# A change to a kernel

A Trainium2 kernel in raw Bass. Each change is traced through the code before it is run; then its result is given, and at the end why.

## The inputs

From the reference program:

~~~python
kernel_name = 'mk_xattn_ffn_d1_seqx_r4_8b2873'
~~~

The reference program's inputs, by name, type and shape:

~~~text
x: float32 [32, 128, 256]
ctx_768: float32 [32, 128, 192]
L0_xattn_Wq: float32 [256, 256]
L0_xattn_bq: float32 [256]
L0_xattn_Wk: float32 [192, 256]
L0_xattn_bk: float32 [256]
L0_xattn_Wv: float32 [192, 256]
L0_xattn_bv: float32 [256]
L0_xattn_Wo: float32 [256, 256]
L0_xattn_bo: float32 [256]
L0_ffn_clip_x: float32 [1]
L0_ffn_clip_down: float32 [1]
L0_ffn_w_gate: float32 [704, 256]
L0_ffn_w_up: float32 [704, 256]
L0_ffn_w_down: float32 [256, 704]
~~~

## The kernel

This version passes the check below. Parts that the changes do not touch are left out, as marked.

~~~python
import math
from contextlib import ExitStack
import concourse.bass as bass
from concourse import mybir
F32 = mybir.dt.float32
BF16 = mybir.dt.bfloat16
I16 = mybir.dt.int16
ALU = mybir.AluOpType
ACT = mybir.ActivationFunctionType
AX = mybir.AxisListType
P = 128
B, S, C = 32, 128, 256
CK = 192
CK2 = CK - P
H, D = 16, 16
I = 704
M6 = 6
LASTM = I - 5 * P
KC = C // P
# ... lines 20 to 24 left out
ROUND = 12582912.0
G = 4
GT = G * P
NG = B // G
LATE = B - 1
BEGIN, END = -6, B - 1
class Ix:
    def __init__(self, c, i=None, n=B):
        self.c, self.i, self.n = c, i, n
    def __add__(self, k):
        return Ix(self.c + k, self.i, self.n)
    def __sub__(self, k):
        return self + -k
    @property
    def par(self):
        return self.c % 2
    def there(self):
        return self.i is not None or 0 <= self.c < self.n
    def count(self, per=1, more=1):
        k = per * self.c + more
        return k if self.i is None else self.i * (2 * per) + k
    def pair_count(self, per, more=0):
        k = per * (self.c // 2) + more
        return k if self.i is None else self.i * per + k
    def of(self, ap, width=1):
        if self.i is None:
            return ap[:, self.c * width:(self.c + 1) * width]
        return ap[:, bass.ds(self.i * (2 * width) + self.c * width, width)]
    def rows(self, dram, width=1, more=0, n=1):
        k = self.c * width + more
        return dram[k:k + n] if self.i is None else dram[bass.ds(self.i * (2 * width) + k, n)]
def wait(eng, sem, value):
    if not isinstance(value, int) or value > 0:
        eng.wait_ge(sem, value)
# ... lines 59 to 61 left out
def xattn_ffn(nc, x, ctxT, Wq, Wk, Wv, Wo, vectors, w_gate, w_up, w_down, consts, out):
    with ExitStack() as stack:
        def sb(name, shape, dt=F32):
            return stack.enter_context(nc.sbuf_tensor(name, shape, dt))
# ... lines 66 to 68 left out
            return stack.enter_context(nc.semaphore(name))
        X = sb("X", [P, B, C])
        consts_sb = sb("consts_sb", [P, P + 4])
# ... lines 72 to 77 stand in the diff
        ones = sb("ones", [P, P])
        vectors_sb = sb("vectors_sb", [P, 2 + KC + C])
        clip_sb = vectors_sb[:, 0:2]
        bq_sb = vectors_sb[:, 2:2 + KC]
        bo_sb = vectors_sb[:, 2 + KC:].rearrange("p (o c) -> p o c", o=1)
        clip_exp = sb("clip_exp", [P, 2])
        sigq = sb("sigq", [P, 2])
        minus_half = sb("minus_half", [P, 1])
# ... lines 86 to 95 left out
        round_sb = sb("round_sb", [P, 2])
# ... lines 97 to 101 left out
        HMAX = sb("HMAX", [P, M6, NG])
        HMAXS = sb("HMAXS", [P, M6, NG])
        spread_diag = sb("spread_diag", [P, P])
        ps_s = pb("ps_s", [P, 4, 512])
        ps_g = [pb(f"ps_g{k}", [P, 512]) for k in range(4)]
        BANK_A, BANK_B, BANK_C, BANK_D = ps_g
        ps_o = ps_s[:, 0, :]
        ps_up = (ps_s[:, 1, :], ps_s[:, 2, :], ps_s[:, 3, :])
# ... lines 110 to 118 stand in the diff
            "act_up act_h1 act_xqT "
            "pool_init pool_less1 pool_less2 pool_eps1 pool_rs1 pool_ka xh_done pool_bo pool_attn pool_eps2 pool_rs2 z_done "
            "pool_h pool_y "
            "pe_small pe_wT pe_xqT pe_gate pe_up pe_shared pe_y").split()}
        with ExitStack() as phase_a:
# ... lines 124 to 129 stand in the diff
            wo = sba("wo", [P, KC, C])
            stats1 = sba("stats1", [P, 6])
            stats2 = sba("stats2", [P, 6])
            mv1 = [sba(f"mv1_{k}", [P, 2]) for k in range(2)]
            mv2 = [sba(f"mv2_{k}", [P, 2]) for k in range(2)]
            vareps1 = sba("vareps1", [P, 1])
            vareps2 = sba("vareps2", [P, 1])
            less1 = sba("less1", [P, 1])
            less2 = sba("less2", [P, 1])
            rstd1 = sba("rstd1", [P, 1])
            rstd2 = sba("rstd2", [P, 1])
# ... lines 141 to 151 stand in the diff
            rc = sba("rc", [P, H])
            attn = sba("attn", [P, H, D])
            attnT = sba("attnT", [P, KC, P])
            wg_f = sba("wg_f", [P, M6, C])
            wu_f = sba("wu_f", [P, M6, C])
            wg_i = sba("wg_i", [P, M6, C], I16)
            wu_i = sba("wu_i", [P, M6, C], I16)
            wg_q = sba("wg_q", [P, M6, C], BF16)
# ... lines 160 to 172 left out
        h16 = [sb(f"h16{k}", [P, 5, GT], I16) for k in range(2)]
        h165 = sb("h165", [P, GT], I16)
        hq = [sb(f"hq{k}", [P, 5, GT], BF16) for k in range(2)]
        hq5 = sb("hq5", [P, GT], BF16)
# ... lines 177 to 185 stand in the diff
            return 8 * (j // 2) + 2 * w + j % 2
        block = stack.enter_context(nc.Block())
        def gate_or_up_load(eng, w_dram, w_sb, landed):
# ... lines 189 to 193 left out
        def down_load(eng):
            wd = w_down.rearrange("(k p) i -> p k i", p=P)
            eng.dma_start(wd_f[:, :, 0:I], wd).then_inc(s["wd_in"], 16)
            eng.dma_start(wd_f[:, :, I:I + LASTM], wd[:, :, 5 * P:I]).then_inc(s["wd_in"], 16)
        WEIGHT_CHUNKS = [[(kind, m) for m in ms] for kind in range(3) for ms in ((0, 1, 2, 3), (4, 5))]
        def turned(n):
            bank, emptied, count = ((BANK_XT, "dve_max", B), (BANK_SPARE, "dve_max", B),
# ... lines 201 to 212 stand in the diff
        STRIPS = [bank[:, :] for bank in ps_g]
        GP = [(1, 3, 4)] * (NG - 1) + [(1, 3)]
        def up_read(i):
# ... lines 216 to 227 left out
        def group(ap, g):
            return ap[:, G * g:G * (g + 1), :]
        def spread_max(eng, nth):
# ... lines 231 to 238 stand in the diff
                wait(eng, s[f"x{b.par}_in"], (b - 2).pair_count(16, 16))
                eng.dma_start(b.of(X), b.rows(x).rearrange("o t c -> t o c")).then_inc(s[f"x{b.par}_in"], 16)
            def load_wo():
                rows = Wo.rearrange("(c k v e d) n -> c e v d k n", c=2, k=2, v=2, e=2)
                for c in range(2):
                    for e in range(2):
# ... lines 245 to 274 stand in the diff
            load_x(Ix(5))
            batch_steps(step)
            for g in range(NG):
                for half in range(2):
# ... lines 279 to 282 left out
                    at = G * g + 2 * half
                    eng.dma_start(out[at:at + 2].rearrange("o t c -> t o c"),
                                  y[g % 2][half][:, :, :]).then_inc(s[f"out{g % 2}_done"], 16)
            for t in range(2):
                eng.wait_ge(s["dve_res"], NG + 1 + t)
                eng.dma_start(out[B - 2 + t], y[(NG - 1) % 2][1][:, t, :]).then_inc(s[f"out{(NG - 1) % 2}_done"], 16)
# ... lines 289 to 291 left out
        def _(eng):
            def keep_busy(bank, stationary, moving, times):
                for _ in range(times):
                    eng.matmul(bank[:, :], stationary, moving, start=True, stop=True)
            eng.wait_ge(s["pool_init"], 2)
# ... lines 297 to 303 stand in the diff
                while True:
                    at -= 1
                    if at < 0:
                        at, step = len(chain) - 1, step - 1
                        if step.i is None and step.c < BEGIN:
                            return
                    _, offset, emptied, per, nth = chain[at]
                    before = step + offset
# ... lines 312 to 331 stand in the diff
                    return
                tenant(b, "Q", "C")
                if n.i is None and n.c == 0:
                    eng.wait_ge(s["wq_in"], 16)
                wait(eng, s["act_xt"], n.count())
                for c in range(KC):
                    for k in range(KC):
# ... lines 339 to 354 stand in the diff
                    return
                wait(eng, s["xh_done"], n.count())
                for c in range(KC):
                    mm = eng.transpose(bank[:, c * P:(c + 1) * P], xh[n.par][:, c * P:(c + 1) * P], ident[:, :])
                mm.then_inc(s["pe_xt"], 1)
            def project_out(m, bank=BANK_WO):
                if not m.there():
                    return
                if m.i is None and m.c == 0:
                    eng.wait_ge(s["wo_in"], 128)
                wait(eng, s["dve_at"], m.count())
                for k in range(KC):
                    mm = eng.matmul(bank[:, 0:C], attnT[:, k, :], wo[:, k, :],
                                    start=(k == 0), stop=(k == KC - 1))
                mm.then_inc(s["pe_wo"], 1)
# ... lines 370 to 387 stand in the diff
                if not b.there():
                    return
                wait(eng, s["dve_m"], b.count())
                for e in range(2):
                    at = (P + 16) * e
                    mm = eng.transpose(BANK_M[:, e * P:(e + 1) * P], shifts[:, at:at + P], ident[:, :])
                mm.then_inc(s["pe_m"], 1)
            def shifted_scores(b):
                if not b.there():
                    return
                wait(eng, s["pool_ka"], b.count())
                wait(eng, s["dve_qa"], b.count())
# ... lines 400 to 403 left out
                for c in range(KC):
                    for e in range(2):
                        for w, bank in enumerate(STRIPS):
                            rows, j = slice(32 * w, 32 * w + 32), 2 * c + e
                            mm = eng.matmul(bank[:, j * P:(j + 1) * P], ka[b.par][rows, c, e, :], qa[rows, c, e, :],
                                            start=True, stop=True)
                mm.then_inc(s["pe_st"], 1)
            def weigh(b):
# ... lines 412 to 414 left out
                tenant(b, "PV", "A")
                wait(eng, s["act_v"], m.count())
                wait(eng, s["pool_clip"], m.count())
                wait(eng, s["dve_clip"], m.count())
                weigh_tiles(m, range(4), BANK_A[:, :]).then_inc(s["pe_pv"], 1)
            def weigh_tiles(m, tiles, bank):
# ... lines 421 to 427 stand in the diff
            def turn_weights(n):
                kind = WEIGHT_CHUNKS[n][0][0]
                eng.wait_ge(s["dve_wq"], kind + 1)
                bank, emptied, count = turned(n)
                eng.wait_ge(s[emptied], count)
                for at, (kind, m) in enumerate(WEIGHT_CHUNKS[n]):
                    for k in range(KC):
                        src = wd_q[:, k, m * P:(m + 1) * P] if kind == 2 \
                            else (wg_q, wu_q)[kind][:, m, k * P:(k + 1) * P]
                        mm = eng.transpose(bank[:, (at * KC + k) * P:(at * KC + k + 1) * P], src, ident_bf[:, :])
                mm.then_inc(s["pe_wT"], 1)
            def spread_down_scale():
                eng.wait_ge(s["dve_wscale"], 4)
                for k in range(KC):
                    mm = eng.matmul(ps_t[1][:, k * P:(k + 1) * P], ones[:, :], down_diag[:, k, :],
                                    start=True, stop=True)
                mm.then_inc(s["pe_small"], 1)
# ... lines 445 to 466 stand in the diff
                turn_shifts(b)
                project_out(b - 3)
                turn_weights(0)
                turn_weights(1)
                shifted_scores(b)
                eng.wait_ge(s["pool_clip"], prev.count())
                eng.wait_ge(s["dve_clip"], prev.count())
                weigh_tiles(prev, range(4), BANK_M).then_inc(s["pe_pv"], 1)
# ... lines 475 to 478 left out
                eng.wait_ge(s["dve_clip"], b.count())
                weigh_tiles(b, (0, 1), BANK_A[:, :]).then_inc(s["pe_pv"], 1)
                eng.wait_ge(s["act_exp"], b.count(2, 2))
                weigh_tiles(b, (2, 3), BANK_B[:, :]).then_inc(s["pe_pv"], 1)
# ... lines 483 to 487 left out
                for k in range(KC):
                    eng.wait_ge(s["dve_at"], b.count(1, 1 + k))
                    mm = eng.matmul(BANK_XT[:, 0:C], late_attnT[:, k, :], wo[:, k, :],
# ... lines 491 to 500 left out
            def turn_x(g, tiles=range(G)):
                if g == NG:
                    return
                bank = (ps_o if g or tiles[0] == 0 else BANK_C[:, :]).bitcast(BF16)
# ... lines 505 to 508 left out
                for k in range(KC):
                    for t in tiles:
                        mm = eng.transpose(bank[:, k * GT + t * P:k * GT + (t + 1) * P],
# ... lines 512 to 527 left out
            def shared_gate_up(g):
# ... lines 529 to 531 left out
                for even_gate in (True, False):
                    for k in range(KC):
                        for half in range(2):
                            rows = slice(LASTM * half, LASTM * half + LASTM)
                            gates = (half == 0) == even_gate
                            mm = eng.matmul(ps_t[0 if gates else 1][rows, :], (wgT if gates else wuT)[:, k, cols],
# ... lines 538 to 559 left out
            for g in range(NG):
                rows = slice(LASTM * (g % 2), LASTM * (g % 2) + LASTM)
                for half in range(2):
                    eng.wait_ge(s["dve_hq"], half + 1 if g == 0 else g + 2)
                    wait(eng, s["dve_y"], 2 * (g - 2) + half + 1)
                    bank = ps_up[1 + half] if g % 2 else ps_gate[half]
                    for t in range(2):
                        tok = slice((2 * half + t) * P, (2 * half + t + 1) * P)
                        to = bank[:, t * C:(t + 1) * C]
                        if (g, half, t) == (NG - 1, 1, 1):
                            eng.wait_ge(s["dve_y"], 2 * NG - 3)
                            to = ps_gate[0][:, 0:C]
                        for m in range(5):
                            eng.matmul(to, hq[g % 2][:, m, tok], wdT[:, m, :], start=(m == 0), stop=False)
                        mm = eng.matmul(to, hq5[rows, tok], wdT[rows, 5, :], start=False, stop=True)
                        if t == 1 or (g, half) == (NG - 1, 1):
                            mm.then_inc(s["pe_y"], 1)
        @block.scalar
# ... lines 578 to 591 stand in the diff
                    wait(eng, s["pe_pv"], (b - 2).count())
                    eng.activation(pT[b.par][:, w, :], STRIPS[w], ACT.Relu, scale=-1.0).then_inc(s["act_neg"], 1)
            def exps(b, half):
                if b.there():
                    tiles = pT[b.par][:, 2 * half:2 * half + 2, :]
                    wait(eng, s["act_neg"], b.count(4, 2 * half + 2))
                    eng.activation(tiles, tiles, ACT.Exp, scale=-1.0).then_inc(s["act_exp"], 1)
            def halves(bank):
                return bank[:, 0:C].rearrange("p (k t) -> p k t", k=KC)
            def queries(n):
                wait(eng, s["pe_q"], n.count())
                if n.i is None and n.c == 0:
                    eng.wait_ge(s["vectors_in"], 16)
                wait(eng, s["dve_qa"], (n - 2).count())
                for k in range(KC):
# ... lines 607 to 626 stand in the diff
                wait(eng, s["pe_q"], (n - 1).count())
# ... lines 628 to 646 stand in the diff
            def scale_weights(kind, at):
                eng.wait_ge(s["dve_wscale"], kind + 1)
                src, dst = ((wg_f, wg_i), (wu_f, wu_i), (wd_f, wd_i))[kind]
                if kind == 2:
                    act = eng.activation(dst[:, at // 3, :], src[:, at // 3, :], ACT.Copy,
                                         scale=winv[:, kind, at // 3:at // 3 + 1])
                else:
                    for m in range(at, at + 3):
# ... lines 655 to 657 left out
            def copy_weights(n):
# ... lines 659 to 661 left out
                src = turned(n)[0][:, 0:chunks * C]
                if kind == 2:
                    dst, src = wdT[:, m:m + chunks, :], src.rearrange("p (m c) -> p m c", m=chunks)
# ... lines 665 to 730 left out
            for g in range(1, NG):
                wait(eng, s["dve_hq"], g if g > 1 else 0)
                for m in range(3 if g == 1 else 5):
                    act = eng.activation(h16[g % 2][:, m, :], Hb[:, g, m, :], ACT.Copy, scale=hs[:, m:m + 1])
                if g % 2 == 0:
                    eng.wait_ge(s["dve_hq"], g + 1)
                    act = eng.activation(h165[:, :], hidden(g, 5), ACT.Copy, scale=hs[:, 5:6])
                act.then_inc(s["act_h1"], 1)
# ... lines 739 to 754 stand in the diff
                    wait(eng, s["act_exp"], b.count(2, 1))
                    eng.tensor_scalar(tiles, tiles, 2.0, FLOOR, ALU.min, ALU.max).then_inc(s["pool_clip"], 1)
            def step(b):
                n, m = b + 3, b - 4
                if b.c < B:
                    clip(b - 1)
                own_n = n.there() and (n.i is not None or n.c > 0)
                own_m = m.there() and (m.i is not None or m.c < B - 2)
                if n.there():
                    wait(eng, s["dve_mv1"], n.count())
# ... lines 765 to 794 left out
                if own_n:
                    wait(eng, s["pe_xt"], (n - 2).count())
                    wait(eng, s["pool_rs1"], n.count())
                    wait(eng, s["pool_less1"], n.count(1, 0))
                    eng.tensor_scalar(xh[n.par][:, :], X[:, n.c, :], less1[:, 0:1], rstd1[:, 0:1],
                                      ALU.add, ALU.mult).then_inc(s["xh_done"], 1)
                if own_m:
                    wait(eng, s["pool_rs2"], m.count())
# ... lines 803 to 813 stand in the diff
                    spare_keys(b + 1)
            batch_steps(step)
            for b in range(LATE, B + 2):
                step(Ix(b))
            for m, vareps, rstd in ((B - 2, vareps2, rstd2), (B - 1, vareps1, rstd1)):
                eng.wait_ge(s["dve_mv2"], m + 1)
                eng.tensor_tensor(vareps[:, :], mv2[m % 2][:, 1:2], eps_sb[:, :], ALU.add).then_inc(s["pool_eps2"], 1)
# ... lines 821 to 824 left out
            for g in range(NG):
                for k, m in enumerate(GP[g]):
# ... lines 827 to 830 left out
                    eng.tensor_tensor(hidden(g, m), hidden(g, m), upc[k][:, :], ALU.mult).then_inc(s["pool_h"], 1)
            for g in range(NG - 1):
                eng.wait_ge(s["dve_y"], 2 * g + 1)
                yb = y[g % 2][0][:, :, :]
# ... lines 835 to 842 stand in the diff
                    eng.tensor_reduce(mx[:, :, :], ps_s[:, :, :].rearrange("p w (j t) -> p w j t", j=4),
                                      AX.X, ALU.max).then_inc(s["dve_max"], 1)
            def clamp_max(b):
                if b.there():
                    wait(eng, s["dve_max"], b.count())
                    wait(eng, s["pe_m"], (b - 1).count())
                    if b.i is None and b.c == 0:
                        eng.wait_ge(s["pool_init"], NINIT)
                    to = shifts[:, 16:].rearrange("p (e w r) -> p w r e", e=2, w=4)[:, :, 0:KC, :]
                    eng.tensor_scalar(to, mx[:, :, :].rearrange("p w (c e) -> p w c e", c=KC), CLAMP, LOW - CLAMP,
                                      ALU.min, ALU.max).then_inc(s["dve_m"], 1)
            def shifted_rows(b):
                if b.there():
# ... lines 856 to 860 left out
                    for e in range(2):
                        shift = BANK_M[:, e * P:(e + 1) * P].rearrange("p (o t) -> p o t", o=1).broadcast_to([P, KC, P])
                        rows = eng.scalar_tensor_tensor(out=qa[:, :, e, :], in0=qT[b.par][:, :, :],
# ... lines 864 to 870 left out
                    eng.tensor_scalar(tiles, tiles, FLOOR, None, ALU.max).then_inc(s["dve_clip"], 1)
            def clips(b):
                clip(b, 1)
            def chained(name):
                done = [0]
# ... lines 876 to 882 left out
            def weight_max(kind, m):
# ... lines 884 to 896 left out
                rows = KC if kind == 2 else M6
# ... lines 898 to 925 left out
            def step(b):
                m, n = b - 3, b + 4
                if (n - 1).there():
                    wait(eng, s["dve_st1"], (n - 1).count())
# ... lines 930 to 932 left out
                if (n - 1).there():
                    eng.bn_aggr(mv1[(n - 1).par][:, :], stats1[:, :]).then_inc(s["dve_mv1"], 1)
                    if n.i is None and n.c == 1:
                        eng.wait_ge(s["consts_in"], 16)
                        eng.tensor_tensor(evenodd[:, :], headmask[:, 0:2], headmask[:, 2:4], ALU.add) \
                           .then_inc(s["dve_init"], 1)
                        for e in range(2):
# ... lines 940 to 951 stand in the diff
                clamp_max(b)
                if (m - 1).there():
# ... lines 954 to 959 stand in the diff
                if m.there():
                    wait(eng, s["pe_wo"], m.count())
                    wait(eng, s["pool_bo"], m.count())
                    xb = m.of(X)
                    eng.tensor_tensor(xb, BANK_WO[:, 0:C].rearrange("p (o c) -> p o c", o=1), xb, ALU.add) \
                       .then_inc(s["dve_x1"], 1)
                clips(b - 1)
                turn_back(b - 2)
                if m.there():
                    wait(eng, s["dve_x1"], m.count())
                    wait(eng, s["dve_mv2"], (m - 1).count())
# ... lines 971 to 974 left out
                if m.there():
                    eng.bn_stats(stats2[:, :].rearrange("p (o c) -> p o c", o=1), m.of(X)).then_inc(s["dve_st2"], 1)
                if n.there():
                    eng.bn_stats(stats1[:, :].rearrange("p (o c) -> p o c", o=1), n.of(X)).then_inc(s["dve_st1"], 1)
            def whole_weights(n):
                eng.wait_ge(s["act_w16"], n + 1)
                src, dst = ((wg_i, wg_q), (wu_i, wu_q), (wd_i, wd_q))[n]
                eng.tensor_copy(dst[:, :, :], src[:, :, :]).then_inc(s["dve_wq"], 1)
            def steps(b):
                step(b)
                if b.i is None and b.c in MAXIMA:
                    for kind, chunk in MAXIMA[b.c]:
# ... lines 987 to 992 stand in the diff
                    small_step(eng.tensor_scalar(clip_exp[:, :], clip_exp[:, :], 1.0, None, ALU.add))
                    small_step(eng.reciprocal(sigq[:, :], clip_exp[:, :]))
                    small_step(eng.tensor_scalar(sigq[:, :], sigq[:, :], 1.0 / QMAX, None, ALU.mult))
            def residual(m, bank):
                wait(eng, s["pe_wo"], m.count())
                wait(eng, s["pool_bo"], m.count())
                xb = m.of(X)
                eng.tensor_tensor(xb, bank[:, 0:C].rearrange("p (o c) -> p o c", o=1), xb, ALU.add) \
                   .then_inc(s["dve_x1"], 1)
            def statistics(m):
                eng.wait_ge(s["dve_x1"], m.count())
                eng.wait_ge(s["dve_mv2"], (m - 1).count())
# ... lines 1005 to 1013 left out
            def last_batches():
# ... lines 1015 to 1034 left out
                for half in range(2):
                    heads, cols = slice(8 * half, 8 * half + 8), slice(C * half, C * half + C)
# ... lines 1037 to 1250 left out
~~~

## The check

Each version is built for the chip and then run in the instruction-level simulator with its race detector on. The run must end, and the outputs must be finite and agree with the reference within bounds. A version can fail by a data race, a semaphore race, a deadlock, NaN or inf, wrong values, a read of memory that it has not written, or a refusal by the build. The simulator fills memory that was never written with NaN and refuses most reads of bytes that still belong to an earlier tile.

## Change 1, to the kernel above

~~~diff
--- before.py
+++ after.py
@@ -72,6 +72,11 @@
         ident = consts_sb[:, 0:P]
         headmask = consts_sb[:, P:P + 4]
         evenodd = sb("evenodd", [P, 2])
+        bk_sb = sb("bk_sb", [P, KC])
+        evenodd_bk = sb("evenodd_bk", [P, KC, 2])
+        bv_sb = sb("bv_sb", [P, KC])
+        bv_wide = sb("bv_wide", [P, KC, P])
+        bo_all = sb("bo_all", [P, 1, C])
         own_rows = sb("own_rows", [P, 2])
         spare_row = sb("spare_row", [P, KC, 2])
         ident_bf = sb("ident_bf", [P, P], BF16)
@@ -110,9 +115,9 @@
         ps_gate = (BANK_A, BANK_B)
         ps_t = (BANK_C, BANK_D)
         s = {n: sem(n) for n in (
-            "consts_in vectors_in wk_in wq_in wv_in wo_in ctx0_in ctx1_in x0_in x1_in wg_in wu_in wd_in out0_done out1_done "
-            "pe_s pe_m pe_st pe_pv pe_k pe_xt pe_v pe_q pe_wo "
-            "dve_init dve_max dve_m dve_qa dve_clip dve_o dve_rc dve_at dve_divided dve_x1 dve_st1 dve_st2 dve_mv1 dve_mv2 "
+            "consts_in vectors_in wk_in wq_in wv_in wo_in bk_in bv_in ctx0_in ctx1_in x0_in x1_in wg_in wu_in wd_in out0_done out1_done "
+            "pe_bias pe_s pe_m pe_st pe_pv pe_k pe_xt pe_v pe_q pe_wo "
+            "dve_init dve_bv dve_bo dve_max dve_m dve_qa dve_clip dve_o dve_rc dve_at dve_divided dve_x1 dve_st1 dve_st2 dve_mv1 dve_mv2 "
             "dve_zmax dve_small dve_w dve_neg dve_wmax dve_wscale dve_wq dve_part dve_scales dve_xc dve_h dve_hs dve_hmax dve_h16 "
             "dve_hq dve_y dve_xr dve_xqT dve_res "
             "pool_clip act_exp act_neg act_km act_xt act_v act_q act_misc act_w16 act_wT act_xr act_silu act_silu5 "
@@ -124,6 +129,7 @@
             def sba(name, shape, dt=F32):
                 return phase_a.enter_context(nc.sbuf_tensor(name, shape, dt))
             ctx = [sba(f"ctx{k}", [P, 2, S]) for k in range(2)]
+            ctx_tail = [sba(f"ctx_tail{k}", [P, 2, S]) for k in range(2)]
             wq = sba("wq", [P, KC, C])
             wk = sba("wk", [P, 2, C])
             wv = sba("wv", [P, 2, C])
@@ -141,11 +147,12 @@
             xh = [sba(f"xh{k}", [P, C]) for k in range(2)]
             xhT = sba("xhT", [P, KC, S])
             qT = [sba(f"qT{k}", [P, KC, S]) for k in range(2)]
-            km = [sba(f"km{k}", [P, KC, 2, S]) for k in range(2)]
+            kms = [sba(f"kms{k}", [P, 2, KC, 2, S]) for k in range(2)]
+            km = [kms[k // 2][:, k % 2, :, :, :] for k in range(4)]
             ka = [sba(f"ka{k}", [P, KC, 2, S]) for k in range(2)]
             qa = sba("qa", [P, KC, 2, S])
             shifts = sba("shifts", [P, 2 * P + 16])
-            vaug = [sba(f"vaug{k}", [P, H, 32]) for k in range(2)]
+            vaug = [sba(f"vaug{k}", [P, H, 32]) for k in range(4)]
             mx = sba("mx", [P, 4, 4])
             pT = [sba(f"pT{k}", [P, 4, 512]) for k in range(2)]
             o32 = sba("o32", [P, H, 32])
@@ -177,9 +184,9 @@
         y = [[sb(f"y{k}{h}", [P, 2, C]) for h in range(2)] for k in range(2)]
         TENANTS = {
             "A": [("T0", 0, "act_neg", 4, 1), ("PV", -1, "dve_o", 1, 1)],
-            "B": [("T1", 0, "act_neg", 4, 2), ("K", 2, "act_km", 2, 2)],
+            "B": [("T1", 0, "act_neg", 4, 2), ("K", 3, "act_km", 2, 2)],
             "C": [("T2", 0, "act_neg", 4, 3), ("Q", 2, "act_q", 1, 1)],
-            "D": [("T3", 0, "act_neg", 4, 4), ("V", 1, "act_v", 1, 1)],
+            "D": [("T3", 0, "act_neg", 4, 4), ("V", 2, "act_v", 1, 1)],
         }
         BANK_M, BANK_XT, BANK_WO, BANK_SPARE = [ps_s[:, k, :] for k in range(4)]
         def head(w, j):
@@ -201,12 +208,12 @@
                                     (BANK_C[:, :], "dve_neg", 2), (BANK_D[:, :], "dve_neg", 2),
                                     (BANK_M, "dve_o", B - 1), (BANK_SPARE, "act_wT", 2))[n]
             return bank.bitcast(BF16), emptied, count
-        early = (LATE - 1) % 2
+        early, early_keys = (LATE - 1) % 2, (LATE - 1) % 4
         late_o = ka[early][:, :, :, :].rearrange("p c e t -> p (c e t)").rearrange("p (h r) -> p h r", h=H)
-        late_attn = km[early][:, 0, :, :].rearrange("p e t -> p (e t)").rearrange("p (h d) -> p h d", h=H)
-        late_attnT = km[early][:, 1, :, :]
+        late_attn = km[early_keys][:, 0, :, :].rearrange("p e t -> p (e t)").rearrange("p (h d) -> p h d", h=H)
+        late_attnT = km[early_keys][:, 1, :, :]
         late_rc = mx[:, :, :].rearrange("p w j -> p (w j)")
-        MAXIMA = {0: [(0, m) for m in range(6)], 1: [(1, 0), (1, 1)], 2: [(1, 2)], 3: [(1, 3)], 4: [(1, 4)], 5: [(1, 5)]}
+        MAXIMA = {0: [(0, m) for m in range(6)], 2: [(1, 0), (1, 1)], 3: [(1, 2)], 4: [(1, 3)], 5: [(1, 4)], 6: [(1, 5)]}
         MAXIMA.update({8 + m: [(2, m)] for m in range(6)})
         SCALED = {7: (0, 0), 8: (0, 3), 13: (1, 0), 14: (1, 3), 19: (2, 0), 26: (2, 3)}
         ROUNDED = {9: 0, 15: 1, 27: 2}
@@ -231,8 +238,10 @@
             eng.wait_ge(s["dve_part"], nth)
             eng.matmul(ps_o[:, 256:256 + P], ones[:, :], spread_diag[:, :], start=True, stop=True) \
                .then_inc(s["pe_small"], 1)
-        NINIT = 9
-        NCONST = 6
+        def keys_read(b):
+            return 4 * (b.c // 2) + 4
+        NINIT = 11
+        NCONST = 5
         @block.sync
         def _(eng):
             def load_x(b):
@@ -245,30 +254,42 @@
                         for v in range(2):
                             at = 64 * c + 32 * e + 16 * v
                             eng.dma_start(wo[at:at + 16, :, :], rows[c, e, v]).then_inc(s["wo_in"], 16)
-            def load_ctx(b):
-                wait(eng, s["pe_v"], (b - 2).count())
-                src = b.rows(ctxT)
-                eng.dma_start(ctx[b.par][:, 0:1, :], src[:, 0:P, :].rearrange("o c t -> c o t")) \
-                   .then_inc(s[f"ctx{b.par}_in"], 16)
-                eng.dma_start(ctx[b.par][0:CK2, 1:2, :], src[:, P:CK, :].rearrange("o c t -> c o t")) \
-                   .then_inc(s[f"ctx{b.par}_in"], 16)
+            def load_ctx(n):
+                k = n // 2
+                wait(eng, s["pe_v"], n - 2)
+                done = s[f"ctx{k % 2}_in"]
+                eng.dma_start(ctx[k % 2][:, :, :], ctxT[n:n + 2, 0:P, :].rearrange("b c t -> c b t")).then_inc(done, 16)
+                for half in (0, CK2):
+                    eng.dma_start(ctx_tail[k % 2][half:half + CK2, :, :],
+                                  ctxT[n:n + 2, P:CK, :].rearrange("b c t -> c b t")).then_inc(done, 16)
+            def load_bv():
+                cols = Wv[CK:CK + 1, :].rearrange("o (c k v e d) -> c e v d (o k)", c=2, k=2, v=2, e=2)
+                for c in range(2):
+                    for e in range(2):
+                        at = 64 * c + 32 * e
+                        for k in range(KC):
+                            eng.dma_start(bv_sb[at:at + 32, k:k + 1], cols[c, e][:, :, k:k + 1],
+                                          allow_slow_non_contiguous=True).then_inc(s["bv_in"], 16)
             def step(b):
                 if b.i is None and b.c < 0:
                     return
                 if (b + 6).there():
                     load_x(b + 6)
-                if (b + 2).there():
-                    load_ctx(b + 2)
+                if b.c % 2 == 0 and b.c + 4 < B:
+                    load_ctx(b.c + 4)
                 if b.i is None and b.c == 0:
+                    load_bv()
+                    load_wo()
+                if b.i is None and b.c == 1:
                     gate_or_up_load(eng, w_up, wu_f, "wu_in")
-                if b.i is None and b.c == 1:
-                    load_wo()
                 if b.i is None and b.c == 2:
                     down_load(eng)
             load_x(Ix(0))
-            load_ctx(Ix(0))
+            load_ctx(0)
+            eng.dma_start(bk_sb[:, :], Wk[CK:CK + 1, :].rearrange("o (k p) -> p (o k)", p=P),
+                          allow_slow_non_contiguous=True).then_inc(s["bk_in"], 16)
             load_x(Ix(1))
-            load_ctx(Ix(1))
+            load_ctx(2)
             for b in (2, 3, 4):
                 load_x(Ix(b))
             gate_or_up_load(eng, w_gate, wg_f, "wg_in")
@@ -297,7 +318,6 @@
             keep_busy(BANK_A, ones[:, :], vaug[0][:, :, :].rearrange("p h d -> p (h d)"), 2)
             keep_busy(BANK_A[:, 0:P], ones[:, :], ones[:, :], 1)
             eng.wait_ge(s["consts_in"], 16)
-            eng.wait_ge(s["dve_init"], 2)
             def tenant(b, name, bank):
                 chain = TENANTS[bank]
                 at, step = [t[0] for t in chain].index(name), b
@@ -312,20 +332,44 @@
                     if step.i is not None or before.there():
                         wait(eng, s[emptied], before.count(per, nth))
                         return
-            def project_keys(b):
-                n = b + 2
-                if not n.there():
-                    return
-                tenant(b, "K", "B")
-                if n.i is None and n.c == 0:
-                    eng.wait_ge(s["wk_in"], 32)
-                eng.wait_ge(s[f"ctx{n.par}_in"], n.pair_count(32, 32))
-                for c in range(KC):
-                    eng.matmul(BANK_B[:, c * P:(c + 1) * P], wk[:, 0, c * P:(c + 1) * P],
-                               ctx[n.par][:, 0, :], start=True, stop=False)
-                    mm = eng.matmul(BANK_B[:, c * P:(c + 1) * P], wk[0:CK2 + 1, 1, c * P:(c + 1) * P],
-                                    ctx[n.par][0:CK2 + 1, 1, :], start=False, stop=True)
-                mm.then_inc(s["pe_k"], 1)
+            def begin_keys(n, bank):
+                k, c = n.c // 2, n.c % 2
+                eng.wait_ge(s[f"ctx{k % 2}_in"], 48 * (k // 2) + 48)
+                eng.matmul(bank[:, 0:2 * S], wk[:, 0, c * P:(c + 1) * P], ctx[k % 2][:, :, :].rearrange("p b t -> p (b t)"),
+                           start=True, stop=False)
+            def end_keys(n, bank):
+                k, c = n.c // 2, n.c % 2
+                eng.matmul(bank[:, 0:2 * S], wk[CK2:P, 1, c * P:(c + 1) * P],
+                           ctx_tail[k % 2][CK2:P, :, :].rearrange("p b t -> p (b t)"),
+                           start=False, stop=True).then_inc(s["pe_k"], 1)
+            def begin_values(n, to):
+                eng.matmul(to, ctx[n.c // 2 % 2][:, n.par, :], wv[:, 0, :], start=True, stop=False)
+            def end_values(n, to):
+                eng.matmul(to, ctx_tail[n.c // 2 % 2][0:CK2, n.par, :], wv[0:CK2, 1, :],
+                           start=False, stop=True).then_inc(s["pe_v"], 1)
+            def first_keys():
+                eng.wait_ge(s["wk_in"], 32)
+                for n, bank in ((Ix(0), BANK_B), (Ix(1), BANK_D)):
+                    begin_keys(n, bank)
+                    end_keys(n, bank)
+            def project_keys_and_values(b):
+                keys, values = b + 3, b + 2
+                if keys.there():
+                    tenant(b, "K", "B")
+                    begin_keys(keys, BANK_B)
+                if values.there():
+                    tenant(b, "V", "D")
+                    begin_values(values, BANK_D[:, 0:C])
+                if keys.there():
+                    end_keys(keys, BANK_B)
+                if values.there():
+                    end_values(values, BANK_D[:, 0:C])
+            def spread_bias():
+                eng.wait_ge(s["wo_in"], 128)
+                eng.wait_ge(s["dve_bv"], 1)
+                for k in range(KC):
+                    mm = eng.matmul(BANK_SPARE[:, 0:C], bv_wide[:, k, :], wo[:, k, :], start=(k == 0), stop=(k == KC - 1))
+                mm.then_inc(s["pe_bias"], 1)
             def project_queries(b):
                 n = b + 2
                 if not n.there():
@@ -339,16 +383,6 @@
                         mm = eng.matmul(BANK_C[:, c * P:(c + 1) * P], wq[:, k, c * P:(c + 1) * P],
                                         xhT[:, k, :], start=(k == 0), stop=(k == KC - 1))
                 mm.then_inc(s["pe_q"], 1)
-            def project_values(b):
-                n = b + 1
-                if not n.there():
-                    return
-                tenant(b, "V", "D")
-                if n.i is None and n.c == 0:
-                    eng.wait_ge(s["wv_in"], 32)
-                eng.matmul(BANK_D[:, 0:C], ctx[n.par][:, 0, :], wv[:, 0, :], start=True, stop=False)
-                eng.matmul(BANK_D[:, 0:C], ctx[n.par][0:CK2 + 1, 1, :], wv[0:CK2 + 1, 1, :],
-                           start=False, stop=True).then_inc(s["pe_v"], 1)
             def turn_rows(b, bank=BANK_XT):
                 n = b + 2
                 if not n.there():
@@ -370,18 +404,20 @@
             def scores(b):
                 if not b.there():
                     return
-                wait(eng, s["act_km"], b.count(2, 2))
+                eng.wait_ge(s["act_km"], keys_read(b))
                 wait(eng, s["act_q"], b.count())
                 wait(eng, s["dve_qa"], (b - 1).count())
                 if (b + 1).there() and (b.i is not None or b.c > 0):
                     wait(eng, s["act_xt"], (b + 1).count())
                 if (b - 4).there():
                     wait(eng, s["dve_x1"], (b - 4).count())
+                if b.c > 2:
+                    eng.wait_ge(s["dve_bo"], 1)
                 for c in range(KC):
                     for w in range(4):
                         rows = slice(32 * w, 32 * w + 32)
                         mm = eng.matmul(ps_s[:, w, 2 * c * P:2 * (c + 1) * P], qT[b.par][rows, c, :],
-                                        km[b.par][rows, c, :, :].rearrange("p e t -> p (e t)"),
+                                        km[b.c % 4][rows, c, :, :].rearrange("p e t -> p (e t)"),
                                         start=True, stop=True)
                 mm.then_inc(s["pe_s"], 1)
             def turn_shifts(b):
@@ -421,7 +457,7 @@
                 strips = bank.rearrange("p (k n v t) -> p k v n t", k=2, n=4, v=2)
                 for w in tiles:
                     for j in range(4):
-                        mm = eng.matmul(strips[32 * j:32 * j + 32, w // 2, w % 2], vaug[m.par][:, head(w, j), :],
+                        mm = eng.matmul(strips[32 * j:32 * j + 32, w // 2, w % 2], vaug[m.c % 4][:, head(w, j), :],
                                         pT[m.par][:, w, j * P:(j + 1) * P].rearrange("p (n t) -> p n t", n=4),
                                         start=True, stop=True)
                 return mm
@@ -445,22 +481,35 @@
             def step(b):
                 if b.i is None and b.c == 0:
                     keep_busy(BANK_A, ones[:, :], wq[:, :, :].rearrange("p k c -> p (k c)"), 1)
-                if b.i is None and b.c == -1:
+                if b.c < -1:
+                    if b.c == -2:
+                        first_keys()
+                        turn_rows(b)
+                        project_queries(b)
+                    return
+                if b.c == -1:
                     scores(b + 1)
-                    project_keys(b)
                     turn_rows(b, BANK_A)
                     project_queries(b)
-                    project_values(b)
+                    eng.wait_ge(s["act_km"], 4)
+                    eng.wait_ge(s["wv_in"], 32)
+                    begin_keys(b + 3, BANK_B)
+                    begin_values(b + 1, BANK_D[:, 0:C])
+                    end_keys(b + 3, BANK_B)
+                    end_values(b + 1, BANK_D[:, 0:C])
+                    begin_values(b + 2, BANK_D[:, C:])
+                    end_values(b + 2, BANK_D[:, C:])
                     return
                 turn_shifts(b)
                 project_out(b - 3)
                 turn_rows(b)
+                if b.c == 2:
+                    spread_bias()
                 shifted_scores(b)
                 scores(b + 1)
                 weigh(b)
-                project_keys(b)
                 project_queries(b)
-                project_values(b)
+                project_keys_and_values(b)
             def last_batches():
                 b, prev = Ix(LATE), Ix(LATE - 1)
                 keep_busy(BANK_B, wg_q[:, 1, 0:P], wg_q[:, 0:2, 0:C], 8)
@@ -578,14 +627,14 @@
         def _(eng):
             for dst, src, landed in ((consts_sb[:, :], consts, "consts_in"),
                                      (wk[:, 0, :], Wk[0:P, :], "wk_in"),
-                                     (wk[0:CK2 + 1, 1, :], Wk[P:CK + 1, :], "wk_in"),
+                                     (wk[CK2:P, 1, :], Wk[P:CK, :], "wk_in"),
                                      (wq[:, :, :], Wq.rearrange("(k p) n -> p k n", p=P), "wq_in"),
                                      (vectors_sb[:, :], vectors, "vectors_in")):
                 eng.dma_start(dst, src).then_inc(s[landed], 16)
             eng.wait_ge(s["pool_init"], 3)
             eng.activation(small[:, 9:10], eps_sb[:, :], ACT.Exp)
             eng.dma_start(wv[:, 0, :], Wv[0:P, :]).then_inc(s["wv_in"], 16)
-            eng.dma_start(wv[0:CK2 + 1, 1, :], Wv[P:CK + 1, :]).then_inc(s["wv_in"], 16)
+            eng.dma_start(wv[0:CK2, 1, :], Wv[P:CK, :]).then_inc(s["wv_in"], 16)
             def negative(b, w):
                 if b.there():
                     wait(eng, s["pe_st"], b.count())
@@ -607,20 +656,22 @@
                     act = eng.activation(qT[n.par][:, k, :], BANK_C[:, k * P:(k + 1) * P], ACT.Identity,
                                          bias=bq_sb[:, k:k + 1])
                 act.then_inc(s["act_q"], 1)
-            def values(b):
-                wait(eng, s["pe_v"], b.count())
-                wait(eng, s["pe_pv"], (b - 2).count())
-                if b.i is None and b.c == 0:
-                    eng.wait_ge(s["pool_init"], 5)
-                eng.copy(vaug[b.par][:, :, 0:D], BANK_D[:, 0:C].rearrange("p (h d) -> p h d", h=H)) \
-                   .then_inc(s["act_v"], 1)
-            def keys(n):
+            def values(n, bank=BANK_D[:, 0:C]):
+                wait(eng, s["pe_v"], n.count())
+                wait(eng, s["pe_pv"], (n - 4).count())
+                if n.c == 0:
+                    eng.wait_ge(s["pool_init"], 7)
+                eng.copy(vaug[n.c % 4][:, :, 0:D], bank.rearrange("p (h d) -> p h d", h=H)).then_inc(s["act_v"], 1)
+            def keys(n, bank=BANK_B):
+                k, c = n.c // 2, n.c % 2
                 wait(eng, s["pe_k"], n.count())
-                if n.i is None and n.c == 0:
+                if n.c == 0:
                     eng.wait_ge(s["dve_init"], NCONST)
-                wait(eng, s["pe_s"], (n - 2).count())
+                wait(eng, s["pe_s"], 2 * k - 2)
+                wait(eng, s["pool_ka"], 2 * k - 2)
                 for e in range(2):
-                    eng.activation(km[n.par][:, :, e, :], halves(BANK_B), ACT.Copy, scale=evenodd[:, e:e + 1]) \
+                    eng.activation(kms[k % 2][:, :, c, e, :], bank[:, 0:2 * S].rearrange("p (b t) -> p b t", b=2),
+                                   ACT.Identity, scale=evenodd[:, e:e + 1], bias=evenodd_bk[:, c, e:e + 1]) \
                        .then_inc(s["act_km"], 1)
             def rows(n, bank=BANK_XT):
                 wait(eng, s["pe_xt"], n.count())
@@ -628,19 +679,31 @@
                 eng.copy(xhT[:, :, :], halves(bank)).then_inc(s["act_xt"], 1)
             def step(b):
                 n = b + 2
+                if b.c == -2:
+                    keys(Ix(0))
+                    rows(n)
+                    keys(Ix(1), BANK_D)
+                    queries(n)
+                    return
+                if b.c == -1:
+                    rows(n, BANK_A[:, :])
+                    queries(n)
+                    keys(b + 3)
+                    eng.wait_ge(s["pe_v"], 2)
+                    values(b + 1)
+                    values(b + 2, BANK_D[:, C:])
+                    return
                 if n.there():
-                    if n.i is None and n.c == 1:
-                        rows(n, BANK_A[:, :])
-                    else:
-                        rows(n)
+                    rows(n)
                 for w in range(4):
                     negative(b, w)
                 exps(b, 0)
                 if n.there():
-                    keys(n)
                     queries(n)
-                if (b + 1).there():
-                    values(b + 1)
+                if (b + 3).there() and b.c >= 0:
+                    keys(b + 3)
+                if n.there():
+                    values(n)
                 exps(b, 1)
                 if b.i is None and b.c in SCALED:
                     scale_weights(*SCALED[b.c])
@@ -739,16 +802,21 @@
         @block.gpsimd
         def _(eng):
             fills = [(ones[:, :], 1.0), (vaug[0][:, :, :], 1.0), (eps_sb[:, :], EPS), (minus_half[:, :], -0.5),
-                     (vaug[1][:, :, :], 1.0), (round_sb[:, 0:1], ROUND), (round_sb[:, 1:2], 0.0), (HMAX[:, :, :], 0.0),
+                     (vaug[1][:, :, :], 1.0), (vaug[2][:, :, :], 1.0), (vaug[3][:, :, :], 1.0),
+                     (round_sb[:, 0:1], ROUND), (round_sb[:, 1:2], 0.0), (HMAX[:, :, :], 0.0),
                      (shifts[:, :], 0.0)]
             for dst, value in fills:
                 eng.memset(dst, value).then_inc(s["pool_init"], 1)
             eng.wait_ge(s["pool_init"], NINIT)
+            def with_bias(b):
+                if b < 2 or b > 29:
+                    return []
+                return [b - 2] if b < 9 else [2 * b - 11, 2 * b - 10] if b < 13 else [b + 2]
             def spare_keys(n):
-                wait(eng, s["act_km"], n.count(2, 2))
+                eng.wait_ge(s["act_km"], keys_read(n))
                 wait(eng, s["pe_st"], (n - 2).count())
                 row = spare_row[:, :, :].rearrange("p c (e o) -> p c e o", o=1).broadcast_to([P, KC, 2, S])
-                eng.tensor_tensor(ka[n.par][:, :, :, :], km[n.par][:, :, :, :], row, ALU.add).then_inc(s["pool_ka"], 1)
+                eng.tensor_tensor(ka[n.par][:, :, :, :], km[n.c % 4], row, ALU.add).then_inc(s["pool_ka"], 1)
             def clip(b):
                 if b.there():
                     tiles = pT[b.par][:, 0:2, :]
@@ -803,11 +871,12 @@
                     wait(eng, s["pool_less2"], m.count())
                     eng.tensor_scalar(Z[:, m.c, :], X[:, m.c, :], less2[:, 0:1], rstd2[:, 0:1],
                                       ALU.add, ALU.mult).then_inc(s["z_done"], 1)
-                if n.there():
-                    if n.i is None and n.c == 0:
-                        eng.wait_ge(s["vectors_in"], 16)
+                for k in with_bias(b.c):
+                    if k == 0:
+                        eng.wait_ge(s["dve_bo"], 1)
                         eng.wait_ge(s["xh_done"], 1)
-                    eng.tensor_tensor(n.of(X), n.of(X), bo_sb[:, :, :], ALU.add).then_inc(s["pool_bo"], 1)
+                    eng.tensor_tensor(X[:, k:k + 1, :], X[:, k:k + 1, :], bo_all[:, :, :], ALU.add) \
+                       .then_inc(s["pool_bo"], 1)
                 if (b + 1).there() and (b.i is not None or b.c >= -1):
                     if b.i is None and b.c == -1:
                         eng.wait_ge(s["dve_init"], NCONST)
@@ -835,8 +904,6 @@
                 eng.tensor_tensor(yb, yb, X[:, G * g:G * g + 2, :], ALU.add).then_inc(s["pool_y"], 1)
         @block.vector
         def _(eng):
-            for k in range(2):
-                eng.memset(ctx[k][CK2:CK2 + 1, 1, :], 1.0).then_inc(s["dve_init"], 1)
             def row_max(b):
                 if b.there():
                     wait(eng, s["pe_s"], b.count())
@@ -940,12 +1007,17 @@
                             row = 16 * (1 - e)
                             spare = ident[:, :].rearrange("p (w r) -> p r w", w=4)[:, row:row + KC, :]
                             eng.tensor_reduce(spare_row[:, :, e], spare, AX.X, ALU.add).then_inc(s["dve_init"], 1)
-                        eng.wait_ge(s["dve_init"], 5)
+                        eng.wait_ge(s["dve_init"], 3)
                         eng.tensor_scalar(own_rows[:, :], evenodd[:, :], D ** 0.5, None, ALU.mult)
                         eng.tensor_scalar(spare_row[:, :, :], spare_row[:, :, :], -1.0, None, ALU.mult) \
                            .then_inc(s["dve_init"], 1)
                         eng.wait_ge(s["pool_rs1"], 1)
                         normalise(xh[0][:, :], X[:, 0, :], mv1[0], rstd1, "xh_done")
+                        eng.wait_ge(s["bk_in"], 16)
+                        for c in range(KC):
+                            biases = eng.tensor_scalar(evenodd_bk[:, c, :], evenodd[:, :], bk_sb[:, c:c + 1],
+                                                       None, ALU.mult)
+                        biases.then_inc(s["dve_init"], 1)
                 if (m - 1).there():
                     wait(eng, s["dve_st2"], (m - 1).count())
                     wait(eng, s["z_done"], (m - 3).count())
@@ -954,6 +1026,11 @@
                     eng.bn_aggr(mv2[(m - 1).par][:, :], stats2[:, :]).then_inc(s["dve_mv2"], 1)
                 turn_heads(b - 2)
                 shifted_rows(b)
+                if b.c == 2:
+                    eng.wait_ge(s["pe_bias"], 1)
+                    eng.wait_ge(s["vectors_in"], 16)
+                    eng.tensor_tensor(bo_all[:, :, :], BANK_SPARE[:, 0:C].rearrange("p (o c) -> p o c", o=1),
+                                      bo_sb[:, :, :], ALU.add).then_inc(s["dve_bo"], 1)
                 if n.there():
                     wait(eng, s[f"x{n.par}_in"], n.pair_count(16, 16))
                     wait(eng, s["dve_mv1"], (n - 1).count())
@@ -987,6 +1064,11 @@
                         weight_max(kind, chunk)
                 if b.i is None and b.c in ROUNDED:
                     whole_weights(ROUNDED[b.c])
+                if b.c == 1:
+                    eng.wait_ge(s["bv_in"], 128)
+                    for k in range(KC):
+                        wide = eng.tensor_scalar(bv_wide[:, k, :], ones[:, :], bv_sb[:, k:k + 1], None, ALU.mult)
+                    wide.then_inc(s["dve_bv"], 1)
                 if b.i is None and b.c == 3:
                     eng.tensor_copy(ident_bf[:, :], ident[:, :]).then_inc(s["dve_init"], 1)
                     eng.wait_ge(s["act_misc"], 1)
~~~

### Trace

1. Hunks in order.
 - New SBUF: `bk_sb`, `evenodd_bk`, `bv_sb`, `bv_wide`, `bo_all`.
 - New semaphores: `bk_in`, `bv_in`, `pe_bias`, `dve_bv`, `dve_bo`.
 - `ctx_tail` x2; `km` becomes four views of two `kms`; `vaug` goes from 2 to 4.
 - `TENANTS`: K offset 2 to 3 in bank B, V offset 1 to 2 in bank D.
 - `late_*` views use `early_keys`; `MAXIMA` moves one step later.
 - `NINIT` 11, `NCONST` 5, new `keys_read`.
 - Sync: paired `load_ctx`, `load_bv`, the `bk_sb` load, weight loads reordered.
 - PE: `dve_init` wait removed, keys per pair and chunk, values interleaved, `spread_bias`, `scores` waits and km index, vaug index, prologue steps.
 - ACT: the bias row leaves the wk and wv loads; `values`, `keys` and `step` change.
 - Pool: fills, `with_bias`, `spare_keys`. DVE: context memsets removed, bias products added.

2. Key arithmetic. `keys(n)` has k=n//2 and c=n%2, and writes `kms[k % 2][:, :, c, e, :]`, shape [P,2,S], from 256 columns viewed as [P,2,128]. Batch 5 is read as `km[5 % 4]`=km[1]=kms[0][:,1]; pair 2 writes kms[0], batch half 1. They match. Bias: `evenodd_bk[:, c, :]`=evenodd*bk column c, with bk_sb[p,c]=Wk[192, c*128+p]. Masked rows get 0*x+0, so the spare row remains zero.

3. Contraction. Keys use rows 0..127, then rows 64..127 of `wk[CK2:P, 1]` and `ctx_tail[CK2:P]`. Values use rows 0..63 of the tail. Both tail halves are loaded by `for half in (0, CK2)`. Operands share start partitions 64 or 0, which are legal row positions. Can two row tiles meet in one PSUM bank? Outside `first_keys`, `end_keys` writes B and `end_values` writes D; keys 1 go to D at step -2, and the `act_km` 4 wait at step -1 stands before the first values there. Within a group the first matmul uses all 128 rows, so it overlaps the second in rows, and the shifted scores that follow on the bank come after their `tenant` wait; the skill's PSUM page warns only about different row tiles at once. In bank D at step -1, the second group's `start=True` follows the completed first group. Closed.

4. Context slots. A load is 3 DMAs = 48; `begin_keys` waits `48 * (k // 2) + 48`. Pair 0: ctx0 48; pair 2: ctx0 96; pair 15: ctx1 384, and 8 loads of 48 = 384. Loads occur at b=0,2,...,26 for n=4..30. Load 4 waits `pe_v` 2 (values 0 and 1, PE step -1); load 8 waits 6 (values 5, PE step 3, issued at sync step 4). Keys 5 ran at PE step 2, ahead of them. The wait also implies the previous load on that semaphore landed, so counts cannot mix. Values n+2 always follow a keys call that waited for their pair. Closed.

5. Prologue. PE step -2 writes keys 0 in B, keys 1 in D, rows 0 in XT and queries 0. ACT order is keys(0), rows(0), keys(1), queries(0). `project_queries` needs `act_xt` 1, which ACT reaches after `dve_init` 5. DVE increments: evenodd 1, spare rows 3, scaled row 4, `evenodd_bk` 5. Its `bk_in` wait depends only on a DMA issued at the start. PE does not block DVE there. At step -1 `act_km` 4 guards both B and D. ACT waits `pe_v` 2 before reading either half of D, so it cannot collide with the second value group. The vaug fills end at the seventh fill and ACT waits 7; the fill total is 11=`NINIT`. Closed. Hidden waits on these semaphores are not decidable here.

6. Tenants. T1(0) in B looks back to K at step -1 with offset 3: keys 2, `act_km` 6, produced by ACT step -1. T3(0) looks back to values 1: `act_v` 2. Middle: K at b=10 waits `act_neg` 42, from shifted scores 10, issued earlier in that step. Last: b=28 makes keys 31 and b=29 makes values 31. At b=30 `before.there()` skips K and finds T1(29). Closed.

7. Key readiness and reuse. PE step 1, scores(2): `keys_read` 8, needing keys(3), ACT step 0. Step 3, scores(4): 12, keys(5), ACT step 2. Scores(30) needs 64, keys(31), ACT step 28. Overwrite: keys(4) waits `pe_s` 2 and `pool_ka` 2, covering batches 0 and 1. ACT does this at step 1; scores(1) and spare_keys(1) belong to step 0. No cycle. vaug: values(4) waits `pe_pv` 1, weigh(0), PE step 1; ACT values(4) is at step 2. Closed.

8. Value bias. Normalised weights sum to one, so bv passes unchanged into attention, and bv@Wo joins bo. Wo places feature (c k v e d) at partition 64c+32e+16v+d, chunk k; `load_bv` places (v d) over 32 partitions at 64c+32e. They match. Eight DMAs give 128, the awaited value. Broadcasting bv over 128 stationary columns gives the same row on each token partition.

9. `BANK_SPARE` at step 2. Previous content is scores(2). PE `turn_shifts(2)` waits `dve_m` 3, and `clamp_max` waits `dve_max` 3, so the maximum was read. Next writer scores(3) waits `dve_bo` 1. Is there a cycle? DVE step 2 reaches the bias add after `shifted_rows(2)`, which needs `pe_m`, issued before `spread_bias`. `dve_bv` comes from the end of DVE step 1. `wo_in` comes from sync step 0, behind only `pe_v` 2. Row maximum 3 cannot precede the add, since scores(3) waits `dve_bo` 1. `bv_wide` reads `ones`, already covered by DVE's `NINIT` wait in `clamp_max(0)`. Closed.

10. `with_bias`: b=2..8 gives 0..6; 9 gives 7,8; 10 gives 9,10; 11 gives 11,12; 12 gives 13,14; 13..29 gives 15..31. All 32 occur once, in order. DVE step 3 needs `pool_bo` 1, from Pool step 2. Raw X readers come first: at b=12, xh(14) was Pool step 11, and its statistics preceded that through `dve_mv1`. At b=13, xh(15) was step 12. Pool's waits for `xh_done` 15 and 16, before `less1` in those steps, cover these two reads. For k=0 `xh_done` covers the DVE normalisation. Closed.

11. Late aliases: `early_keys`=30%4=2, batch 30's view; batch 31 uses km[3], so it is not overwritten. `late_attnT` keeps shape [P,2,128]. `MAXIMA` ends kind 1 at step 6, ahead of its scaling at 13; wu is issued at sync step 1 and first used at DVE step 2.

12. Build. The `bv_sb` DMA pairs a [32,1] destination with a [2,16,1] source: equal element counts, different ranks. `(o k)` merges a size-one axis. The Trainium skill does not say how the builder treats either. Growth is about 12.3 KiB per partition: 2 KiB ctx_tail, 4 KiB kms, 4 KiB vaug, about 2 KiB bias. Left-out allocations prevent a total.

13. No printed line yields a fault. The riskiest new access is `spread_bias` into `BANK_SPARE`, closed by `dve_m` before it and by `eng.wait_ge(s["dve_bo"], 1)` in `scores` after it. What is left is the build's view of the bias DMA shapes, the space total and hidden literal counts. The forecast is a pass.

Verdict before the run: it passes the check (chance of passing: 77 in 100).

### Result

The version failed with a data race.

~~~text
PsumBankConflict: PSUM bank conflict (core 0): PE WRITE(ps_g1) and the earlier Activation READ(ps_g1) both use PSUM bank 5, partitions 0-31, and nothing orders them: the earlier instruction is Activation instruction #397 and engine PE is only synchronized with Activation instructions through #396.
Prior Instruction I-4398 : ACT Activation wait:S[pe_pv]>=29 out=[dt.float32@pT0_set+512:[[2048, 128], [1, 512]]] in=[dt.float32@ps_g1_set:[[512, 128], [1, 512]], 0, -1, 0] func=ActivationFunctionType.Relu  update:S[act_neg]++1
Current Instruction I-2657 :  PE Matmult out=[dt.float32@ps_g1_set:[[512, 128], [1, 512]]] in=[dt.bfloat16@wg_q_set:[[1536, 128], [1, 512]], dt.bfloat16@wg_q_set+256:[[1536, 128], [1, 128]]] start_tensor_calc=True stop_tensor_calc=True tile_size=(128, 128) tile_position=(0, 0) 
~~~

## Trying a fix

The message sets a PE write to `ps_g1` against ACT instruction #397, a Relu reading it after `pe_pv` 29. In `negative(b, w)` that is b=30, w=1: `BANK_B`, `act_neg` 122. The write has `wg_q` operands, so it is `keep_busy(BANK_B, ...)` opening `last_batches`. PE reached #396 through `weigh(30)`, whose tenant PV waits `act_neg` 121. Before the change `project_values(30)` made values 31, and `tenant(b, "V", "D")` waited 124, covering every strip. With V at offset 2, `values = b + 2` is 32, so `if values.there():` skips that wait; keys and queries are skipped too. A repair that keeps these writes in `BANK_B` must order them after that read. A wait before `keep_busy` supplies this directly; 124 restores the lost order. The other printed `keep_busy` in `step`, on `BANK_A`, follows `act_xt` 2.

~~~diff
--- before.py
+++ after.py
@@ -513,4 +513,5 @@
             def last_batches():
                 b, prev = Ix(LATE), Ix(LATE - 1)
+                eng.wait_ge(s["act_neg"], prev.count(4, 4))
                 keep_busy(BANK_B, wg_q[:, 1, 0:P], wg_q[:, 0:2, 0:C], 8)
                 turn_shifts(b)
~~~

`prev` is batch 30, so the wait is for 4*30+4 = 124, past the read counted at 122. ACT needs only `pe_st` 31 and `pe_pv` 29 to get there, both issued by PE already, so no cycle arises. The late weighing still has `act_v` 32 from T3(30), which looks back to values 31. What could remain is a fault in the left-out tail, where moved tensors may share bytes differently. A pass is likely. Chance of passing: 80 in 100.

The patched version passed the check.

The run confirms the added order; no chip ran the patched version. The wait cures the race and keeps the whole change. Bank B alone needs 122, so 124 also holds `keep_busy` behind the reads of C and D, as the V tenant wait did before the change. "The late weighing still has `act_v` 32 from T3(30)" guesses that the left-out lines of `shifted_scores` make that tenant call.

## Why change 1 failed

The deciding rule is on the Trainium skill's PSUM page: TensorE and ScalarE must not access one bank and quadrant at once. Until the change, the V tenant wait of the last step protected the dummy matmuls, though it was written for bank D. A chip may raise `PSUM_COLLISION` and return wrong reads, and an early write also destroys unread scores.

The trace in hindsight. Step 6 went wrong. It recorded "b=29 makes values 31" and then checked only waits that remain. It never asked what the removed `project_values` wait at step 30 also protected. No step visited the unchanged `keep_busy(BANK_B, ...)`, which has no wait of its own. So step 13's "No printed line yields a fault" is false as well, since that call is printed. Listing the calls of step 30 would have shown that no wait there reaches the read of bank B; the patched version puts one in front of the write.

Step 1 is too broad: `late_o` keeps `early`, and only the kind 1 entries of `MAXIMA` move. Step 9's "behind only `pe_v` 2" omits a wait: in sync step 0 `load_x(6)` also waits for `x0_in` 48, which only loads supply, so the answer on the cycle holds. Step 12's growth is 2048 + 4096 + 4096 + 2080 = 12320 bytes, about 12.03 KiB, not 12.3.

To carry over. When a change moves a pipeline stage one step earlier, list the semaphore waits that vanish from the last step. Check every unchanged access that follows, dummy matmuls into PSUM included, for one that relied on them.
